# A change to a kernel

A Trainium2 kernel in raw Bass. Each change is traced through the code before it is run; then its result is given, and at the end why.

## The inputs

From the reference program:

~~~python
kernel_name = 'mk_gps_d1_gnn_r8_e6e063'
~~~

The reference program's inputs, by name, type and shape:

~~~text
x: float32 [6250, 256]
src: int32 [100000]
dst: int32 [100000]
L0_gnn_Wb: float32 [3, 256, 128]
L0_gnn_Wc: float32 [3, 256, 128]
L0_gnn_bc: float32 [3, 128]
L0_gnn_conv_bias: float32 [3, 256]
L0_gnn_bn_gamma: float32 [3, 256]
L0_gnn_bn_beta: float32 [3, 256]
L0_gnn_fc_W: float32 [1024, 256]
L0_gnn_fc_b: float32 [256]
L0_mix_w_qkv: float32 [256, 768]
L0_mix_b_qkv: float32 [768]
L0_mix_kln_g: float32 [32]
L0_mix_kln_b: float32 [32]
L0_mix_vln_g: float32 [32]
L0_mix_vln_b: float32 [32]
L0_mix_w1: float32 [256, 256]
L0_mix_b1: float32 [256]
L0_mix_w2: float32 [256, 256]
L0_mix_b2: float32 [256]
L0_ffn_Wr: float32 [256, 8]
L0_ffn_br: float32 [8]
L0_ffn_ln_g: float32 [8, 256]
L0_ffn_ln_b: float32 [8, 256]
L0_ffn_W1: float32 [8, 256, 1024]
L0_ffn_b1: float32 [8, 1024]
L0_ffn_W2: float32 [8, 1024, 256]
L0_ffn_b2: float32 [8, 256]
~~~

## The kernel

This version passes the check below. Parts that the changes do not touch are left out, as marked.

~~~python
import concourse.bass as bass
from concourse import mybir
from contextlib import ExitStack, contextmanager
FP32 = mybir.dt.float32
BF16 = mybir.dt.bfloat16
I32 = mybir.dt.int32
ALU = mybir.AluOpType
ACT = mybir.ActivationFunctionType
AX = mybir.AxisListType.X
N = 6250
E = 100000
C = 256
CH = C // 128
P = 125
NT = N // P
# ... lines 16 to 35 left out
EXPERTS = 8
HID = 1024
BLOCKS = -(-2 * N // 128) + EXPERTS
ROWS = BLOCKS * 128
KH = HID // 128
W2_LO = NT * C // (EXPERTS * C)
class Chain:
    def __init__(self, eng, sem):
        self.eng, self.sem, self.base, self.n = eng, sem, 0, 0
    def link(self, ins):
        self.mark(ins)
        self.wait()
# ... lines 48 to 50 left out
    def wait(self):
        self.eng.wait_ge(self.sem, self.base + self.n)
# ... lines 53 to 62 left out
def loop2(eng, chain, pairs, per, body):
    n0 = chain.n if chain else 0
    body(0, True)
    if chain:
        assert chain.n - n0 == per, ("links of a step", chain.n - n0, per)
    with eng.Fori(1, pairs) as i:
        if chain:
            with chain.loop(i, 1, per):
                body(i, False)
        else:
            body(i, False)
    if chain:
        chain.looped(pairs - 1, per)
def pipelined(eng, chain, pairs, head, tail, per, body):
    def at(i):
        return lambda b, k: 0 <= 2 * i + b + k < 2 * pairs
    for i in range(head):
        body(i, at(i))
    with eng.Fori(head, pairs - tail) as i:
# ... lines 82 to 86 left out
    if chain:
        chain.looped(pairs - head - tail, per)
    for i in range(pairs - tail, pairs):
        body(i, at(i))
def halves_to_mean_var(nc, ch, st, mv, half):
    dve = nc.vector
    ch.link(dve.tensor_tensor(half[:, :], st[:, :, 1], st[:, :, 4], ALU.subtract))
    ch.link(dve.tensor_scalar(half[:, :], half[:, :], 0.5, None, ALU.mult))
    ch.link(dve.tensor_tensor(mv[:, :, 0], st[:, :, 4], half[:, :], ALU.add))
    ch.link(dve.tensor_tensor(half[:, :], half[:, :], half[:, :], ALU.mult))
    ch.link(dve.tensor_tensor(mv[:, :, 1], st[:, :, 2], st[:, :, 5], ALU.add))
    ch.link(dve.scalar_tensor_tensor(mv[:, :, 1], mv[:, :, 1], 1.0 / C, half[:, :], ALU.mult, ALU.add))
def build(nc, a, out):
    def dram(name, shape, dt=FP32):
        return nc.dram_tensor(name, shape, dt, kind="Internal").ap()
    d = dict(
        order=dram("order_d", [NPAD, 4]), rank=dram("rank_d", [NPAD], I32), dinv=dram("dinv_d", [NPAD]),
        srcp=dram("srcp_d", [RUN_ROWS + 64], I32), runs=dram("runs_d", [RUN_ROWS, SLOTS], I32),
        tab=dram("tab_d", [NPAD, TW + 1]), xnt=dram("xnt_d", [NT, 128, CH * P]),
        cw=dram("cw_d", [N, TW]),
        agg=dram("agg_d", [NPAD + SET * NG, 4, TW]), ht=dram("ht_d", [NT, 128, 2 * L * P]),
        xg=dram("xg_d", [ROWS + 128, C]), yg=dram("yg_d", [ROWS, C]), x2=dram("x2_d", [N, C]),
    )
    top = ExitStack()
    @contextmanager
    def phase(tag, clear=False):
        with ExitStack() as c:
            sems = []
            def sb(name, shape, dt=FP32):
                return c.enter_context(nc.sbuf_tensor(f"{tag}_{name}", shape, dt))
            def ps(name, shape=(128, 512), dt=FP32):
                return c.enter_context(nc.psum_tensor(f"{tag}_{name}", list(shape), dt))
            def sm(name, swdge=False):
                if swdge:
                    return top.enter_context(nc.semaphore(f"{tag}_{name}"))
                sems.append(c.enter_context(nc.semaphore(f"{tag}_{name}")))
                return sems[-1]
            with ExitStack() as work:
                yield work, sb, ps, sm
            if clear:
                with nc.Block() as block:
                    @block.sync
                    def _(sp):
                        for s in sems:
                            sp.sem_clear(s)
    with top:
        def keep(stack, name, shape, dt=FP32):
            return stack.enter_context(nc.sbuf_tensor(name, shape, dt))
        ident = keep(top, "ident", [128, 128])
# ... lines 136 to 141 stand in the diff
            xst = keep(nodes, "x_stats", [P, NT, 6])
            with ExitStack() as early:
                mv = keep(early, "mv", [P, NT, 2])
                rstd = keep(early, "rstd", [P, NT])
                kvbd = keep(early, "kvbd", [128, CH, 128])
                rank_t = keep(early, "rank_t", [128, HIST_A], I32)
                node_row = keep(early, "node_row", [128, HIST_A, 4])
                phase_histogram(nc, phase, a, d, ident, x_sb, rank_t, node_row)
                phase_nodes(nc, phase, a, d, ident, x_sb, mv, rstd, kvbd, rank_t, node_row)
                phase_edges(nc, phase, a, d, ident)
                stats = keep(early, "bn_stats", [128, 2 * L, NT, 6])
                phase_conv(nc, phase, a, d, ident, stats)
                phase_mix(nc, phase, a, d, ident, x_sb, mv, rstd, kvbd, stats, xst)
# ... lines 155 to 162 stand in the diff
    W = 16
    PAIRS = COLS // W // 2
    with phase("h", clear=True) as (c, sb, ps, sm):
        dst = sb("dst", [P, COLS], I32)
        hi_i = sb("hi_i", [P, COLS], I32)
        lo_i = sb("lo_i", [P, COLS], I32)
        hi = sb("hi", [P, COLS], BF16)
        lo = sb("lo", [P, COLS], BF16)
        iota_i = sb("iota_i", [P, 128], I32)
        iota = sb("iota", [P, 128], BF16)
        iota_f = sb("iota_f", [HIST_A, BINS])
        one_hi = sb("one_hi", [P, 2, W, HIST_A], BF16)
        diff = sb("diff", [P, 2, W, HIST_A], BF16)
        unit = sb("unit", [P, 1])
        one_lo = sb("one_lo", [P, 2, W, 128], BF16)
        zero_b = sb("zero_b", [P, 128], BF16)
        zero_i = sb("zero_i", [1, 512], I32)
        zero_f = sb("zero_f", [(NPAD - N) // 2, 2 * (TW + 1)])
# ... lines 181 to 188 left out
        bin_i = sb("bin_i", [HIST_A, 128], I32)
# ... lines 190 to 196 left out
        rank_i = sb("rank_i", [HIST_A, 128], I32)
        node_i = sb("node_i", [128, HIST_A], I32)
# ... lines 199 to 202 left out
        s_dst, s_fill, s_pad, s_run, s_gp, s_dve = (sm(n) for n in
            ("dst", "fill", "pad", "run", "gp", "dve"))
# ... lines 205 to 211 left out
        def _(sp):
# ... lines 213 to 222 left out
            sp.dma_start(x_sb[:, :, :], a["x"].rearrange("(p t) c -> p t c", t=NT)).then_inc(s_x, 16)
# ... lines 224 to 231 left out
        def _(pool):
# ... lines 233 to 235 left out
            nc.gpsimd.memset(ident[:, :], 0.0).then_inc(s_gp, 1)
            nc.gpsimd.memset(below[:, :], 1.0).then_inc(s_gp, 1)
            pool.wait_ge(s_gp, 4)
            nc.gpsimd.affine_select(out=ident[:, :], in_=ident[:, :], compare_op=ALU.not_equal, fill=1.0,
                                    base=0, pattern=[[-1, 128]], channel_multiplier=1).then_inc(s_gp, 1)
            nc.gpsimd.affine_select(out=below[:, :], in_=below[:, :], compare_op=ALU.is_gt, fill=0.0,
# ... lines 242 to 247 left out
            pool.dma_start(d["tab"][N:NPAD, :].rearrange("(p r) w -> p (r w)", r=2), zero_f[:, :]).then_inc(s_init, 16)
# ... lines 249 to 263 left out
            loop2(pool, None, PAIRS, 0, differences)
            pool.wait_ge(s_init, 16 * (1 + 4 * (SET * NG // 128)))
        @block.vector
        def _(dve):
# ... lines 268 to 274 left out
            nc.vector.tensor_single_scalar(hi_i[:, :], dst[:, :], 7, op=ALU.logical_shift_right)
# ... lines 276 to 287 left out
            loop2(dve, None, PAIRS, 0, step)
# ... lines 289 to 301 left out
            ch.link(v.tensor_single_scalar(bin_i[:, :], bin_i[:, :], 2, op=ALU.logical_shift_right))
# ... lines 303 to 329 left out
        def _(act):
# ... lines 331 to 340 left out
            loop2(act, None, PAIRS, 0, ones_hi)
# ... lines 342 to 344 left out
        def _(pe):
# ... lines 346 to 354 left out
            loop2(pe, None, PAIRS, 0, step)
# ... lines 356 to 365 left out
            nc.tensor.transpose(p_tr[:, 64:64 + HIST_A], cnt[:, :], ident[0:HIST_A, 0:HIST_A])
            nc.tensor.transpose(p_tr[:, 128:128 + HIST_A], first[:, :], ident[0:HIST_A, 0:HIST_A])
            pe.wait_ge(s_rank, 1)
            nc.tensor.transpose(p_tr[:, 0:HIST_A], rank[:, :], ident[0:HIST_A, 0:HIST_A]).then_inc(s_tr, 1)
def phase_nodes(nc, phase, a, d, ident, x_sb, mv, rstd, kvbd, rank_t, node_row):
    KV = 2 * C
    G = 2 * HEADS
    with phase("n", clear=True) as (c, sb, ps, sm):
# ... lines 374 to 381 left out
        st = sb("st", [P, NT, 6])
# ... lines 383 to 403 left out
        s_sq, s_cen, s_gd, s_gstd, s_nrm, s_kn, s_kva, s_zero, s_din, s_end, s_kvd = (sm(n) for n in
            ("sq", "cen", "gd", "gstd", "nrm", "kn", "kva", "zero", "din", "end", "kvd"))
# ... lines 406 to 412 left out
        tab = d["tab"][0:N, :].rearrange("(p t) w -> p t w", t=NT)
        @block.sync
        def _(sp):
# ... lines 416 to 423 left out
            sp.dma_start(dinv[:, :], d["dinv"][0:N].rearrange("(p t) -> p t", t=NT)).then_inc(s_din, 16)
# ... lines 425 to 436 left out
            loop2(sp, None, NT // 2, 0, step)
# ... lines 438 to 443 left out
        def _(dve):
# ... lines 445 to 447 left out
            with dve.Fori(0, NT) as t:
                nc.vector.bn_stats(st[:, bass.ds(t, 1), :].rearrange("p o s -> p (o s)"),
                                   x_sb[:, bass.ds(t, 1), :].rearrange("p o c -> p (o c)"))
            dve.drain()
            halves_to_mean_var(nc, ch, st, mv, half)
# ... lines 453 to 461 left out
            def normalise(t, b, first):
                if not first:
                    dve.wait_ge(s_tp, t - 1)
                nc.vector.tensor_scalar(xn[:, b, :], x_sb[:, bass.ds(t, 1), :].rearrange("p o c -> p (o c)"),
# ... lines 466 to 506 left out
            for h in range(CH):
                for q in range(4):
                    r = slice(32 * q, 32 * q + 32)
                    nc.vector.tensor_scalar(kvbd[r, h, r], p_kv[r, h * 128 + 32 * q:h * 128 + 32 * q + 32],
                                            1.0 / N, None, ALU.mult)
        @block.gpsimd
        def _(pool):
# ... lines 514 to 542 left out
            loop2(pool, None, NT // 2, 0, step)
# ... lines 544 to 585 left out
        def _(pe):
# ... lines 587 to 594 left out
            def transposes(t, b, first):
# ... lines 596 to 598 left out
                for k in range(CH):
                    last = nc.tensor.transpose(p_t[b][:, k * P:(k + 1) * P], xn[:, b, k * 128:(k + 1) * 128], ident[0:P, 0:P])
# ... lines 601 to 634 left out
def phase_edges(nc, phase, a, d, ident):
    COLS = GROUPS * CHUNKS
    CPI = SET * STEP
    with phase("e", clear=True) as (c, sb, ps, sm):
# ... lines 639 to 645 left out
        start_i = sb("start_i", [128, GROUPS], I32)
        own = sb("own", [128, GROUPS])
        slot_i = sb("slot_i", [128, CHUNKS], I32)
# ... lines 649 to 651 left out
        runs = sb("runs", [128, GROUPS, SLOTS], I32)
        valid = sb("valid", [128, COLS])
        take = sb("take", [128, COLS])
        idx = sb("idx", [128, GROUPS, CHUNKS], I32)
# ... lines 656 to 658 left out
        iters_i = sb("iters_i", [1, SETS], I32)
        iters = sb("iters", [1, SETS])
        upto = sb("upto", [1, SETS])
        base_i = sb("base_i", [1, SETS], I32)
        carry = sb("carry", [1, 1])
        top = sb("top", [1, 4])
        pass_i = sb("pass_i", [1, 1], I32)
        from_i = sb("from_i", [1, SETS], I32)
        set_i = sb("set_i", [1, SETS], I32)
        e2 = sb("e2", [128, NG])
        zero_b = sb("zero_b", [128, TW], BF16)
        ibuf = sb("ibuf", [128, STEP, SET], I32)
# ... lines 671 to 682 left out
        s_ib, s_pe, s_max, s_dg, s_set, s_ev, s_acc, s_pass, s_sum_ld, s_max_ld, s_st, s_sum_used = (sm(n) for n in
            ("ib", "pe", "max", "dg", "set", "ev", "acc", "pass", "sum_ld", "max_ld", "st", "sum_used"))
# ... lines 685 to 688 left out
        def passes(eng):
            eng.wait_ge(s_npass, 1)
            return eng.value_load(pass_i[0:1, 0:1], min_val=1, max_val=E // SLOTS + 2)
        def set_iters(eng, t):
            n = eng.value_load(iters_i[0:1, bass.ds(t, 1)], min_val=1, max_val=CHUNKS // STEP)
            first = eng.value_load(base_i[0:1, bass.ds(t, 1)], min_val=0, max_val=1 << 19)
            return n, first
        @block.sync
        def _(sp):
# ... lines 698 to 701 left out
            def halves(t, buf, r, sem, load):
                for h in range(2):
                    mem = buf[h * NG:(h + 1) * NG, :, :]
                    if load:
# ... lines 706 to 708 left out
            def load(t):
                t = sp.value_load(from_i[0:1, bass.ds(t, 1)], min_val=0, max_val=SETS)
                halves(t, sum_in, 0, s_sum_ld, True)
                halves(t, max_in, 2, s_max_ld, True)
            def store(t, k):
                sp.wait_ge(s_ev, k + 2)
                halves(t, sum_out, 0, s_st, False)
                sp.wait_ge(s_acc, k + 1)
                halves(t, max_out, 2, s_st, False)
                sp.wait_ge(s_st, 64 * (k + 1))
# ... lines 719 to 722 left out
            with sp.Fori(0, n_pass) as p:
                sp.wait_ge(s_from, p + 1)
                sp.nop(nofuse=True)
                load(0)
                with sp.Fori(0, SETS - 1) as t:
# ... lines 728 to 730 left out
                    load(t + 1)
# ... lines 732 to 735 left out
        def _(pool):
# ... lines 737 to 743 left out
            with pool.Fori(0, n_pass) as p:
# ... lines 745 to 752 left out
                with pool.Fori(0, SETS) as t:
                    n, first = set_iters(pool, t)
                    with pool.Fori(0, n) as i:
# ... lines 756 to 769 left out
        def _(dve):
# ... lines 771 to 776 left out
            for h in range(2):
                lanes = slice(h * NG, (h + 1) * NG)
                last = v.tensor_copy(e2[lanes, :], ident[lanes, lanes])
# ... lines 780 to 793 left out
            ch.link(v.reduce_max(top[:, 0:1], row[:, :], axis=AX))
            ch.link(v.tensor_scalar(top[:, 1:2], top[:, 0:1], SLOTS + 0.5, 1.0 / SLOTS, ALU.add, ALU.mult))
            ch.link(v.tensor_copy(pass_i[:, :], top[:, 1:2]))
            ch.link(v.tensor_copy(top[:, 2:3], pass_i[:, :]))
            ch.link(v.tensor_tensor(top[:, 3:4], top[:, 2:3], top[:, 1:2], ALU.is_gt))
            ch.link(v.tensor_tensor(top[:, 2:3], top[:, 2:3], top[:, 3:4], ALU.subtract))
            v.tensor_copy(pass_i[:, :], top[:, 2:3]).then_inc(s_npass, 1)
# ... lines 801 to 810 left out
            with dve.Fori(0, n_pass) as p:
# ... lines 812 to 817 left out
                ch.link(v.tensor_single_scalar(iters_i[:, :], iters_i[:, :], 2, op=ALU.logical_shift_right))
# ... lines 819 to 833 left out
                with dve.Fori(0, SETS) as t:
# ... lines 835 to 840 left out
                    with dve.Fori(0, n) as i:
# ... lines 842 to 859 left out
        def _(act):
# ... lines 861 to 863 left out
            with act.Fori(0, n_pass) as p:
                act.wait_ge(s_table, p + 1)
                act.nop(nofuse=True)
                with act.Fori(0, SETS) as t:
                    k = p * SETS + t
                    n, first = set_iters(act, t)
                    with act.Fori(0, n) as i:
# ... lines 871 to 889 left out
        def _(pe):
            pe.sem_inc(s_pe, CPI)
            pe.wait_ge(s_two, 1)
            for k in range(3):
                nc.tensor.transpose(p_tr[:, k * 128:k * 128 + GROUPS], two[:, k].rearrange("g h l -> g (h l)"),
                                    ident[0:GROUPS, 0:GROUPS])
            nc.tensor.transpose(p_row[0:1, 0:SETS], most[:, :], ident[0:SETS, 0:SETS]).then_inc(s_tr, 1)
            n_pass = passes(pe)
            with pe.Fori(0, n_pass) as p:
                pe.wait_ge(s_table, p + 1)
                pe.nop(nofuse=True)
                with pe.Fori(0, SETS) as t:
# ... lines 902 to 905 left out
                    for q in range(SET):
                        last = nc.tensor.matmul(p_s[q][:, 0:TW], ident[:, :], sum_in[:, q, :], start=True, stop=False)
                    last.then_inc(s_sum_used, 1)
                    with pe.Fori(0, n) as i:
# ... lines 910 to 917 left out
def phase_conv(nc, phase, a, d, ident, stats):
# ... lines 919 to 925 left out
    with phase("c") as (c, sb, ps, sm):
# ... lines 927 to 930 left out
        rank = sb("rank", [P, NT], I32)
        ibuf = sb("ibuf", [P, 2], I32)
# ... lines 933 to 941 left out
        (s_const, s_dve, s_w16, s_w12, s_wa, s_mx, s_pd, s_pp, s_red, s_ps, s_h, s_tp, s_ht, s_st, s_rank,
         s_ib) = (sm(n) for n in
            ("const", "dve", "w16", "w12", "wa", "mx", "pd", "pp", "red", "ps", "h", "tp", "ht", "st", "rank",
# ... lines 945 to 947 left out
        s_out = [sm(f"out{b}") for b in range(2)]
# ... lines 949 to 951 left out
        def product(eng, b, l, r, h0, h1):
            n = h1 - h0
            return eng.tensor_tensor(
# ... lines 955 to 959 left out
        def _(sp):
            for t, name in ((bc, "L0_gnn_bc"), (cb, "L0_gnn_conv_bias")):
                sp.dma_start(t[:, :], a[name].rearrange("(o l) n -> o (l n)", o=1).to_broadcast([P, t.shape[1]])).then_inc(s_const, 16)
            sp.dma_start(rank[:, :], d["rank"][0:N].rearrange("(p t) -> p t", t=NT)).then_inc(s_rank, 16)
            sp.dma_start(dinv[:, :], d["dinv"][0:N].rearrange("(p t) -> p t", t=NT)).then_inc(s_const, 16)
# ... lines 965 to 970 left out
            loop2(sp, None, NT // 2, 0, step)
        @block.scalar
        def _(act):
# ... lines 974 to 982 left out
            def store(t, b, i, first):
                act.wait_ge(s_tp, t + 1)
                if not first:
                    act.wait_ge(s_out[b], 16 * i)
                    act.wait_ge(s_st, t - 1)
# ... lines 988 to 990 left out
                act.dma_start(d["ht"][bass.ds(t, 1)].rearrange("o p c -> (o p) c"), ht[:, b]).then_inc(s_out[b], 16)
# ... lines 992 to 1001 left out
            with act.Fori(1, NT // 2 - 1) as i:
# ... lines 1003 to 1005 left out
            for b in range(2):
                act.wait_ge(s_out[b], 16 * (NT // 2))
        @block.gpsimd
        def _(pool):
# ... lines 1010 to 1035 left out
            with pool.Fori(1, NT // 2 - 1) as i:
# ... lines 1037 to 1039 left out
        def _(dve):
# ... lines 1041 to 1073 left out
            def statistics(t, b):
# ... lines 1075 to 1078 left out
                last.then_inc(s_st, 1)
# ... lines 1080 to 1099 left out
            with dve.Fori(1, NT // 2 - 1) as i:
# ... lines 1101 to 1104 left out
        def _(pe):
            pe.wait_ge(s_const, 48)
            def transposes(t, b, first):
# ... lines 1108 to 1110 left out
                for k in range(H2):
                    last = nc.tensor.transpose(p_h[b][k // 4][:, (k % 4) * P:(k % 4 + 1) * P],
                                               h[:, b, k * 128:(k + 1) * 128], ident[0:P, 0:P])
                last.then_inc(s_tp, 1)
            def sums(t, b, first):
# ... lines 1116 to 1119 left out
                for k in range(K):
                    last = nc.tensor.matmul(p_s[b][0:P, :], ident[0:P, 0:P], prod[:, b, 1:L, :, k, :],
                                            start=k == 0, stop=k == K - 1)
                last.then_inc(s_ps, 1)
            def step(i, first, last=False):
                for b in range(2):
                    t = 2 * i + b
                    if not (first and b == 0):
                        transposes(t - 1, 1 - b, first)
                    sums(t, b, first)
            step(0, True)
            with pe.Fori(1, NT // 2 - 1) as i:
                step(i, False)
            step(NT // 2 - 1, False, True)
            transposes(NT - 1, 1, False)
def phase_mix(nc, phase, a, d, ident, x_sb, mv, rstd, kvbd, stats, xst):
# ... lines 1136 to 1141 stand in the diff
        wq = sb("wq", [128, CH, C])
        w1 = sb("w1", [128, CH, C])
        w2 = sb("w2", [128, CH, C])
        b_q = sb("b_q", [128, CH])
        b1 = sb("b1", [128, CH])
        gam = sb("gam", [128, H2])
        bet = sb("bet", [128, H2])
        fcb = sb("fcb", [P, C])
        b2 = sb("b2", [P, C])
        bmv = sb("bmv", [128, H2, 2])
        bs = sb("bs", [128, H2])
        bb = sb("bb", [128, H2])
        wqt = sb("wqt", [128, CH, C])
        rt = sb("rt", [128, CH, C])
# ... lines 1156 to 1163 left out
        zeros = sb("zeros", [128, ZB * C])
# ... lines 1165 to 1170 left out
        s_z, s_y, s_gp, s_gt, s_o, s_res, s_zero = (sm(n) for n in ("z", "y", "gp", "gt", "o", "res", "zero"))
        s_out = sm("out", swdge=True)
# ... lines 1173 to 1175 left out
        def _(sp):
# ... lines 1177 to 1181 left out
            sp.dma_start(w1[:, :, :], rows128("L0_mix_w1")).then_inc(s_c, 16)
            sp.dma_start(w2[:, :, :], rows128("L0_mix_w2")).then_inc(s_c, 16)
            sp.dma_start(fcw[:, :, :], rows128("L0_gnn_fc_W")).then_inc(s_c, 16)
            for k in range(CH):
# ... lines 1186 to 1189 left out
                sp.dma_start(b1[:, k:k + 1], a["L0_mix_b1"][k * 128:(k + 1) * 128].rearrange("(p o) -> p o", o=1)).then_inc(s_c, 16)
# ... lines 1191 to 1197 left out
            sp.dma_start(b2[:, :], a["L0_mix_b2"].rearrange("(o n) -> o n", o=1).to_broadcast([P, C])).then_inc(s_c, 16)
            def step(i, first):
                for b in range(2):
                    t = 2 * i + b
                    if not first:
                        sp.wait_ge(s_o, t - 1)
                    sp.dma_start(ht[:, b], d["ht"][bass.ds(t, 1)].rearrange("o p c -> (o p) c")).then_inc(s_ld[b], 16)
                    sp.dma_start(xt[:, b], d["xnt"][bass.ds(t, 1)].rearrange("o p c -> (o p) c")).then_inc(s_ld[b], 16)
            loop2(sp, None, NT // 2, 0, step)
        @block.gpsimd
        def _(pool):
            nc.gpsimd.memset(zeros[:, :], 0.0).then_inc(s_zero, 1)
            pool.wait_ge(s_zero, 1)
            for g in range(0, BLOCKS + 1, ZB):
# ... lines 1212 to 1222 stand in the diff
            ch = Chain(dve, s_dve)
            v = nc.vector
            dve.wait_ge(s_c, N_CONST)
            for k in range(H2):
                v.bn_aggr(bmv[:, k, :], stats[:, k, :, :].rearrange("p t s -> p (t s)"))
            ch.link(v.tensor_tensor(fcb[:, :], fcb[:, :], b2[:, :], ALU.add))
            v.tensor_scalar_add(bs[:, :], bmv[:, :, 1], EPS).then_inc(s_bn, 1)
            dve.wait_ge(s_bns, 1)
            ch.link(v.reciprocal(bb[:, :], bs[:, :]))
            ch.link(v.tensor_tensor(bs[:, :], bb[:, :], gam[:, :], ALU.mult))
            ch.link(v.tensor_tensor(bb[:, :], bs[:, :], bmv[:, :, 0], ALU.mult))
            v.tensor_tensor(bb[:, :], bet[:, :], bb[:, :], ALU.subtract).then_inc(s_bn2, 1)
            dve.wait_ge(s_wqt, 1)
            v.tensor_copy(wqt[:, 0, :], p_a[:, 0:C])
# ... lines 1237 to 1239 left out
            v.tensor_tensor(rt[:, 0, 0:128], rt[:, 0, 0:128], ident[:, :], ALU.add)
            v.tensor_tensor(rt[:, 1, 128:C], rt[:, 1, 128:C], ident[:, :], ALU.add).then_inc(s_rtc, 1)
# ... lines 1242 to 1246 left out
            v.tensor_tensor(c1[:, :], p_b[:, 8:8 + CH], b1[:, :], ALU.add).then_inc(s_c1c, 1)
            def step(i, first):
                for b in range(2):
                    t = 2 * i + b
                    dve.wait_ge(s_z, t + 1)
                    v.scalar_tensor_tensor(z[:, b, :], z[:, b, :], SLOPE, z[:, b, :], ALU.mult, ALU.max).then_inc(s_y, 1)
                    xrow = x_sb[:, bass.ds(t, 1), :].rearrange("p o c -> p (o c)")
# ... lines 1254 to 1259 left out
                    v.bn_stats(xst[:, bass.ds(t, 1), :].rearrange("p o s -> p (o s)"), xrow)
            loop2(dve, ch, NT // 2, 2 * 3, step)
        @block.scalar
        def _(act):
# ... lines 1264 to 1282 left out
            loop2(act, None, NT // 2, 0, step)
        @block.tensor
        def _(pe):
            pe.wait_ge(s_c, N_CONST)
            for half in range(CH):
                for k in range(CH):
                    src = wq[:, k, half * 128:(half + 1) * 128]
                    last = nc.tensor.transpose(p_a[:, half * C + k * 128:half * C + (k + 1) * 128], src, ident[:, :])
# ... lines 1291 to 1296 left out
            for k in range(CH):
                for half in range(CH):
                    last = nc.tensor.matmul(p_a[:, k * C:(k + 1) * C], rt[:, half, k * 128:(k + 1) * 128], w1[:, half, :],
# ... lines 1300 to 1305 left out
            for k in range(CH):
                for half in range(CH):
                    last = nc.tensor.matmul(p_b[:, 8 + k:9 + k], w1[:, half, k * 128:(k + 1) * 128], u[:, half:half + 1],
# ... lines 1309 to 1311 left out
            def step(i, first):
                for b in range(2):
# ... lines 1314 to 1317 left out
                    for f in range(CH):
                        for k in range(CH):
                            last = nc.tensor.matmul(p_g[b][:, f * P:(f + 1) * P], m1[:, k, f * 128:(f + 1) * 128],
                                                    xt[:, b, k * P:(k + 1) * P], start=k == 0, stop=k == CH - 1)
                    last.then_inc(s_gp, 1)
                    if not first:
                        pe.wait_ge(s_res, t - 1)
                    for k in range(CH):
                        nc.tensor.matmul(p_o[b][0:P, 0:C], xt[:, b, k * P:(k + 1) * P], fcw[:, k, :], start=k == 0, stop=False)
                    pe.wait_ge(s_y, t + 1)
                    for k in range(H2):
                        nc.tensor.matmul(p_o[b][0:P, 0:C], z[:, b, k * P:(k + 1) * P], fcw[:, CH + k, :], start=False, stop=False)
                    pe.wait_ge(s_gt, t + 1)
                    for k in range(CH):
# ... lines 1332 to 1338 stand in the diff
        wr = sb("wr", [128, CH, X])
        br = sb("br", [P, X])
        half = sb("half", [P, NT])
        mv = sb("mv", [P, NT, 2])
        mv2 = sb("mv2", [P, NT, 2])
        r1 = sb("r1", [P, NT])
        r2 = sb("r2", [P, NT])
        xt = sb("xt", [128, 2, CH * P])
        lg = sb("lg", [P, NT, X])
        lane_i = sb("lane_i", [P, X], I32)
        e_id = sb("e_id", [P, X])
        red = sb("red", [P, NT])
        tsum = sb("tsum", [P, NT])
        top1 = sb("top1", [P, NT])
# ... lines 1353 to 1360 left out
        fill = sb("fill", [P, X])
        fill_i = sb("fill_i", [P, X], I32)
        end = sb("end", [P, X])
        off = sb("off", [P, X])
        blk_i = sb("blk_i", [1, BLOCKS], I32)
        blk_f = sb("blk_f", [1, BLOCKS])
        blk_g = sb("blk_g", [1, BLOCKS, X])
        ibuf = sb("ibuf", [P, 2, 2], I32)
# ... lines 1369 to 1379 left out
        (s_c, s_gp, s_dve, s_var, s_std, s_xo, s_tp, s_xt, s_lp, s_lg, s_var2, s_std2, s_ex, s_exd, s_lane,
         s_cnt, s_pos, s_xe, s_ib, s_keep, s_ln, s_w1, s_w2, s_lt) = (sm(n) for n in
            ("c", "gp", "dve", "var", "std", "xo", "tp", "xt", "lp", "lg", "var2", "std2", "ex", "exd", "lane",
             "cnt", "pos", "xe", "ib", "keep", "ln", "w1", "w2", "lt"))
# ... lines 1384 to 1388 left out
        def _(sp):
# ... lines 1390 to 1394 left out
            for k in range(CH):
                sp.dma_start(w1[:, k, :].rearrange("p (e h) -> p e h", e=X),
                             a["L0_ffn_W1"][:, k * 128:(k + 1) * 128, :].rearrange("e p h -> p e h")).then_inc(s_w1, 16)
            for k in range(W2_LO):
                sp.wait_ge(s_xe, -(-(k + 1) * X * C // C))
                sp.dma_start(w2_lo[:, k, :].rearrange("p (e c) -> p e c", e=X),
# ... lines 1401 to 1403 left out
        def _(pool):
            g = nc.gpsimd
            g.iota(lane_i[:, :], pattern=[[1, X]], base=0, channel_multiplier=0).then_inc(s_gp, 1)
            g.iota(blk_i[:, :], pattern=[[128, BLOCKS]], base=0, channel_multiplier=0).then_inc(s_gp, 1)
            g.memset(lower[:, :], 1.0).then_inc(s_gp, 1)
            pool.wait_ge(s_gp, 3)
            g.affine_select(out=lower[:, :], in_=lower[:, :], compare_op=ALU.is_gt, fill=0.0, base=0,
                            pattern=[[1, P]], channel_multiplier=-1).then_inc(s_gp, 1)
            def keep_tile(i, first):
                for b in range(2):
                    t = 2 * i + b
                    pool.wait_ge(s_xo, t + 1)
                    g.tensor_copy(x_sb[:, bass.ds(t, 1), :].rearrange("p o c -> p (o c)"), xe[:, b, :]).then_inc(s_keep, 1)
            loop2(pool, None, NT // 2, 0, keep_tile)
            pool.wait_ge(s_pos, 1)
            def step(i, first):
                for b in range(2):
# ... lines 1421 to 1423 left out
                    g.tensor_copy(ibuf[:, b, :], pos[:, :, bass.ds(t, 1)].rearrange("p k o -> p (k o)")).then_inc(s_ib, 1)
# ... lines 1425 to 1431 left out
            loop2(pool, None, NT // 2, 0, step)
# ... lines 1433 to 1435 left out
        def _(act):
# ... lines 1437 to 1445 left out
            loop2(act, None, NT // 2, 0, step)
# ... lines 1447 to 1455 left out
            for e in range(X):
                last = nc.scalar.activation(pick_row[:, e, :], ident[0:X, e:e + 1].to_broadcast([X, 128]), ACT.Copy)
            last.then_inc(s_sh, 1)
            for e in range(X):
                for q in range(2):
                    act.wait_ge(s_wp, 2 * e + q + 1)
                    nc.scalar.activation(b1[:, e * HID + q * 512:e * HID + (q + 1) * 512], p_w[q][:, :], ACT.Copy).then_inc(s_wc, 1)
                for k in range(CH):
                    sl = slice(e * HID, (e + 1) * HID)
                    nc.scalar.activation(w1[:, k, sl], w1[:, k, sl], ACT.Copy, scale=lnt[:, 0, CH * e + k:CH * e + k + 1])
        @block.tensor
        def _(pe):
            pe.wait_ge(s_c, 32)
            def transposes(t, b, first):
# ... lines 1470 to 1472 left out
                for k in range(CH):
                    last = nc.tensor.transpose(p_t[b][:, k * P:(k + 1) * P],
                                               xe[:, b, k * 128:(k + 1) * 128], ident[0:P, 0:P])
# ... lines 1476 to 1489 left out
            def bias_rows(e):
                for q in range(2):
# ... lines 1492 to 1494 left out
                    for k in range(CH):
                        nc.tensor.matmul(p_w[q][:, :], shift[:, CH * e + k, :], w1[:, k, e * HID + q * 512:e * HID + (q + 1) * 512],
# ... lines 1497 to 1499 left out
            for j in range(2):
                last = nc.tensor.transpose(p_ln[:, j * 2 * X:(j + 1) * 2 * X], ln[:, j, :], ident[0:2 * X, 0:2 * X])
# ... lines 1502 to 1513 left out
        def _(dve):
# ... lines 1515 to 1517 left out
            halves_to_mean_var(nc, ch, st, mv, half)
# ... lines 1519 to 1524 left out
            def normalise(t, b, first):
# ... lines 1526 to 1528 left out
                v.tensor_scalar(xe[:, b, :], cols(x_sb, t), mv[:, bass.ds(t, 1), 0], r1[:, bass.ds(t, 1)], ALU.subtract, ALU.mult).then_inc(s_xo, 1)
                dve.wait_ge(s_xo, t + 1)
                v.bn_stats(cols(st, t), xe[:, b, :]).then_inc(s_stat, 1)
# ... lines 1532 to 1543 left out
            halves_to_mean_var(nc, ch, st, mv2, half)
# ... lines 1545 to 1559 left out
            for k, top in enumerate((top1, top2)):
                ch.link(v.reduce_max(top[:, :], lg[:, :, :], axis=AX))
                ch.link(v.tensor_tensor(m1[:, :, :], lg[:, :, :], by_token(top[:, :]), ALU.not_equal))
# ... lines 1563 to 1569 left out
            v.tensor_tensor(gate[:, 0, :], top1[:, :], tsum[:, :], ALU.mult)
            v.tensor_tensor(gate[:, 1, :], top2[:, :], tsum[:, :], ALU.mult)
# ... lines 1572 to 1578 left out
            ch.link(v.tensor_scalar(fill[:, :], p_c[0:P, 8:8 + X], 127.0, None, ALU.add))
            ch.link(v.tensor_copy(fill_i[:, :], fill[:, :]))
            ch.link(v.tensor_single_scalar(fill_i[:, :], fill_i[:, :], 7, op=ALU.logical_shift_right))
            ch.link(v.tensor_copy(fill[:, :], fill_i[:, :]))
            ch.link(v.tensor_scalar(fill[:, :], fill[:, :], 128.0, None, ALU.mult))
            ch.link(v.tensor_tensor_scan(end[:, :], ones[:, 0:X], fill[:, :], 0.0, ALU.mult, ALU.add))
            ch.link(v.tensor_tensor(off[:, :], end[:, :], fill[:, :], ALU.subtract))
            ch.link(v.tensor_tensor(off[:, :], off[:, :], p_c[0:P, 0:X], ALU.add))
            ch.link(v.tensor_tensor(off[:, 1:X], off[:, 1:X], run[:, 0:X - 1, NT - 1], ALU.subtract))
            ch.link(v.tensor_tensor(run[:, :, :], run[:, :, :], both[:, :, :], ALU.subtract))
            ch.link(v.tensor_tensor(run[:, :, :], run[:, :, :], off[:, :].unsqueeze(2).to_broadcast([P, X, NT]), ALU.add))
            for k in range(2):
                ch.link(v.tensor_tensor(m1[:, :, :], pick[:, k], run[:, :, :].rearrange("p e t -> p t e"), ALU.mult))
                ch.link(v.reduce_sum(red[:, :], m1[:, :, :], axis=AX))
                last = v.tensor_copy(pos[:, k, :], red[:, :])
                ch.link(last)
            v.memset(half[:, 0:1], 0.0).then_inc(s_pos, 1)
            ch.link(v.tensor_tensor(blk_g[:, :, :], blk_f[:, :].unsqueeze(2).to_broadcast([1, BLOCKS, X]),
                                    end[0:1, :].unsqueeze(1).to_broadcast([1, BLOCKS, X]), ALU.is_ge))
# ... lines 1598 to 1603 stand in the diff
                    t = 2 * i + b
                    if not first:
                        dve.wait_ge(s_sc[b], 32 * i)
# ... lines 1607 to 1613 stand in the diff
        b2 = sb("b2", [128, X * C])
        xin = sb("xin", [128, 2, C])
        xt = sb("xt", [128, 2, C])
        hs = sb("hs", [128, 2, HID])
        ht = sb("ht", [128, HID])
        ys = sb("ys", [128, 2, C])
        p_x = ps("p_x")
        p_y = ps("p_y")
        p_h = [[ps(f"p_h{b}{q}") for q in range(2)] for b in range(2)]
        p_t = [ps(f"p_t{q}") for q in range(2)]
        s_w2, s_b, s_xtp, s_xt, s_h, s_hb, s_ge, s_tp, s_ta, s_tv, s_y, s_ys = (sm(n) for n in
            ("w2", "b", "xtp", "xt", "h", "hb", "ge", "tp", "ta", "tv", "y", "ys"))
        s_x = [sm(f"x{b}") for b in range(2)]
        s_st = [sm(f"st{b}", swdge=True) for b in range(2)]
        block = c.enter_context(nc.Block())
        xg = d["xg"].rearrange("(t p) c -> p t c", p=128)
# ... lines 1630 to 1637 stand in the diff
                for b in range(2):
                    t = 2 * i + b
                    if not first:
                        sp.wait_ge(s_xtp, t - 1)
                    load(t, b)
            step(0, True)
            for k in range(W2_LO, KH):
# ... lines 1645 to 1654 stand in the diff
                for b in range(2):
# ... lines 1656 to 1664 stand in the diff
                pe.wait_ge(s_x[b], 16 * (i + 1))
                for k in range(CH):
                    last = nc.tensor.transpose(p_x[:, k * 128:(k + 1) * 128], xin[:, b, k * 128:(k + 1) * 128], ident[:, :])
                last.then_inc(s_xtp, 1)
            def hidden(t, b, first):
                e = expert(pe, t)
                if not first:
                    pe.wait_ge(s_hb, t - 1)
                pe.wait_ge(s_xt, t + 1)
                for q in range(2):
                    for k in range(CH):
                        last = nc.tensor.matmul(p_h[b][q][:, :], xt[:, b, k * 128:(k + 1) * 128],
                                                w1[:, k, bass.ds(e * HID + q * 512, 512)], start=k == 0, stop=k == CH - 1)
                    last.then_inc(s_h, 1)
            def h_transposed(t, b, first):
                pe.wait_ge(s_ge, t + 1)
                if not first:
                    pe.wait_ge(s_ta, t)
                    pe.wait_ge(s_tv, t)
                for k in range(KH):
                    last = nc.tensor.transpose(p_t[k // 4][:, (k % 4) * 128:(k % 4 + 1) * 128],
                                               hs[:, b, k * 128:(k + 1) * 128], ident[:, :])
                last.then_inc(s_tp, 1)
            def down(t, b, first):
                e = expert(pe, t)
                pe.wait_ge(s_ta, t + 1)
                pe.wait_ge(s_tv, t + 1)
                if not first:
                    pe.wait_ge(s_ys, t)
                for k in range(KH):
                    last = nc.tensor.matmul(p_y[:, 0:C], ht[:, k * 128:(k + 1) * 128],
                                            (w2_lo[:, k] if k < W2_LO else w2_hi[:, k - W2_LO])[:, bass.ds(e * C, C)],
                                            start=k == 0, stop=k == KH - 1)
                last.then_inc(s_y, 1)
            x_transposed(0, 0)
            def step(i, first):
                for b in range(2):
                    t = 2 * i + b
                    if not (first and b == 0):
                        h_transposed(t - 1, 1 - b, first)
                    hidden(t, b, first)
                    x_transposed(i + b, 1 - b)
# ... lines 1707 to 1715 stand in the diff
                act.wait_ge(s_xtp, t + 1)
                nc.scalar.activation(xt[:, b, :], p_x[:, 0:C], ACT.Copy).then_inc(s_xt, 1)
            def h_copy(t):
                act.wait_ge(s_tp, t + 1)
                nc.scalar.activation(ht[:, 0:512], p_t[0][:, :], ACT.Copy).then_inc(s_ta, 1)
            x_copy(0, 0)
            def step(i, first):
                for b in range(2):
                    t = 2 * i + b
                    if not (first and b == 0):
                        if not (first and b == 1):
                            act.wait_ge(s_y, t - 1)
                        h_copy(t - 1)
# ... lines 1729 to 1737 stand in the diff
            dve.wait_ge(s_b, 16)
            def h_copy(t, first):
                dve.wait_ge(s_tp, t + 1)
                if not first:
                    dve.wait_ge(s_y, t)
                v.tensor_copy(ht[:, 512:], p_t[1][:, :]).then_inc(s_tv, 1)
            def result(t, b, i, first):
                e = expert(dve, t)
                dve.wait_ge(s_y, t + 1)
                if not first:
                    dve.wait_ge(s_st[b], 16 * i)
                v.tensor_tensor(ys[:, b, :], p_y[:, 0:C], b2[:, bass.ds(e * C, C)], ALU.add).then_inc(s_ys, 1)
            def step(i, first):
                for b in range(2):
                    t = 2 * i + b
                    if not (first and b == 0):
                        h_copy(t - 1, first)
                    e = expert(dve, t)
                    if not first:
                        dve.wait_ge(s_tp, t - 1)
                    for q in range(2):
                        dve.wait_ge(s_h, 2 * t + (q + 1))
                        last = v.tensor_tensor(hs[:, b, q * 512:(q + 1) * 512], p_h[b][q][:, :],
                                               b1[:, bass.ds(e * HID + q * 512, 512)], ALU.add)
# ... lines 1762 to 1770 stand in the diff
    BUFS = 5
    with phase("o") as (c, sb, ps, sm):
        x2 = sb("x2", [P, NT, C])
        ibuf = sb("ibuf", [P, BUFS, 2], I32)
        y = sb("y", [P, BUFS, 2, C])
        s_ib, s_one, s_out, s_done = (sm(n) for n in ("ib", "one", "out", "done"))
        s_x = [sm(f"x{j}") for j in range(PIECES)]
        s_y = [sm(f"y{b}", swdge=True) for b in range(BUFS)]
        block = c.enter_context(nc.Block())
        @block.sync
        def _(sp):
            for j in range(PIECES):
                tiles = slice(j * PT, (j + 1) * PT)
                sp.dma_start(x2[:, tiles, :], d["x2"].rearrange("(p t) c -> p t c", t=NT)[:, tiles, :]).then_inc(s_x[j], 16)
            for j in range(PIECES):
                tiles = slice(j * PT, (j + 1) * PT)
                sp.wait_ge(s_out, (j + 1) * PT)
# ... lines 1788 to 1790 left out
        def _(pool):
            def step(i, first):
                for b in range(BUFS):
                    t = BUFS * i + b
                    if not first:
                        pool.wait_ge(s_out, t - BUFS + 1)
                    nc.gpsimd.tensor_copy(ibuf[:, b, :], pos[:, :, bass.ds(t, 1)].rearrange("p k o -> p (k o)")).then_inc(s_ib, 1)
                    pool.wait_ge(s_ib, t + 1)
                    pool.nop(nofuse=True)
                    for k in range(2):
                        nc.gpsimd.indirect_dma_start(out=y[:, b, k, :], out_offset=None, in_=d["yg"][:, :],
                                                     in_offset=bass.IndirectOffsetOnAxis(ap=ibuf[:, b, k:k + 1], axis=0)).then_inc(s_y[b], 16)
            loop2(pool, None, NT // BUFS, 0, step)
        @block.vector
        def _(dve):
            def step(i):
                for b in range(BUFS):
                    t = BUFS * i + b
                    row = x2[:, bass.ds(t, 1), :].rearrange("p o c -> p (o c)")
                    dve.wait_ge(s_y[b], 32 * (i + 1))
                    nc.vector.scalar_tensor_tensor(row, y[:, b, 0, :], gate[:, 0, bass.ds(t, 1)], row, ALU.mult, ALU.add).then_inc(s_one, 1)
                    dve.wait_ge(s_one, t + 1)
                    nc.vector.scalar_tensor_tensor(row, y[:, b, 1, :], gate[:, 1, bass.ds(t, 1)], row, ALU.mult, ALU.add).then_inc(s_out, 1)
            for j in range(PIECES):
                dve.wait_ge(s_x[j], 16)
                with dve.Fori(j * PT // BUFS, (j + 1) * PT // BUFS) as i:
# ... lines 1817 to 1822 left out
def kernel(**inputs):
# ... lines 1824 to 1833 left out
    out = nc.dram_tensor("out_0", (N, C), _mybir.dt.float32, kind="ExternalOutput").ap()
    build(nc, args, out)
    result = _run(nc, [arrays], core_ids=[0])
    return result.results[0]["out_0"]
~~~

## The check

Each version is built for the chip and then run in the instruction-level simulator with its race detector on. The run must end, and the outputs must be finite and agree with the reference within bounds. A version can fail by a data race, a semaphore race, a deadlock, NaN or inf, wrong values, a read of memory that it has not written, or a refusal by the build. The simulator fills memory that was never written with NaN and refuses most reads of bytes that still belong to an earlier tile.

## Change 1, to the kernel above

~~~diff
--- before.py
+++ after.py
@@ -136,6 +136,7 @@
         pos = keep(top, "pos", [P, 2, NT], I32)
         gate = keep(top, "gate", [P, 2, NT])
         blk = keep(top, "blk", [1, BLOCKS], I32)
+        pairs = keep(top, "pairs", [1, 1], I32)
         with ExitStack() as nodes:
             x_mem = keep(nodes, "x_mem", [128, NT * C])
             x_sb = x_mem[0:P, :].rearrange("p (t c) -> p t c", c=C)
@@ -155,8 +156,8 @@
             w1 = keep(nodes, "w1", [128, CH, EXPERTS * HID])
             b1 = keep(nodes, "b1", [128, EXPERTS * HID])
             w2_lo = x_mem[:, 0:W2_LO * EXPERTS * C].rearrange("p (k n) -> p k n", k=W2_LO)
-            phase_route(nc, phase, a, d, ident, x_sb, xst, pos, gate, blk, w1, b1, w2_lo)
-            phase_experts(nc, phase, a, d, ident, blk, w1, b1, w2_lo)
+            phase_route(nc, phase, a, d, ident, x_sb, xst, pos, gate, blk, pairs, w1, b1, w2_lo)
+            phase_experts(nc, phase, a, d, ident, blk, pairs, w1, b1, w2_lo)
         phase_combine(nc, phase, d, out, pos, gate)
 def phase_histogram(nc, phase, a, d, ident, x_sb, rank_t, node_row):
     COLS = E // P
@@ -1136,6 +1137,7 @@
     H2 = 2 * L
     KF = 2 + H2
     ZB = 4
+    YG = 2 * N // 128
     XB = 10
     with phase("m") as (c, sb, ps, sm):
         fcw = sb("fcw", [128, KF, C])
@@ -1212,11 +1214,15 @@
                 n = min(ZB, BLOCKS + 1 - g)
                 pool.dma_start(d["xg"][g * 128:(g + n) * 128, :].rearrange("(p r) c -> p (r c)", p=128),
                                zeros[:, 0:n * C]).then_inc(s_out, 16)
+            for g in range(YG, BLOCKS, ZB):
+                n = min(ZB, BLOCKS - g)
+                pool.dma_start(d["yg"][g * 128:(g + n) * 128, :].rearrange("(p r) c -> p (r c)", p=128),
+                               zeros[:, 0:n * C]).then_inc(s_out, 16)
             for j in range(0, NT, XB):
                 pool.wait_ge(s_res, j + XB)
                 pool.dma_start(d["x2"].rearrange("(p t) c -> p t c", t=NT)[:, j:j + XB, :],
                                x_sb[:, j:j + XB, :]).then_inc(s_out, 16)
-            pool.wait_ge(s_out, 16 * (-(-(BLOCKS + 1) // ZB) + NT // XB))
+            pool.wait_ge(s_out, 16 * (-(-(BLOCKS + 1) // ZB) - (YG - BLOCKS) // ZB + NT // XB))
         N_CONST = 16 * (5 + 2 * 5 + 2 * H2 + 2)
         @block.vector
         def _(dve):
@@ -1332,7 +1338,7 @@
                         last = nc.tensor.matmul(p_o[b][0:P, 0:C], gt[:, b, k * P:(k + 1) * P], w2[:, k, :], start=False, stop=k == CH - 1)
                     last.then_inc(s_o, 1)
             loop2(pe, None, NT // 2, 0, step)
-def phase_route(nc, phase, a, d, ident, x_sb, st, pos, gate, blk, w1, b1, w2_lo):
+def phase_route(nc, phase, a, d, ident, x_sb, st, pos, gate, blk, pairs, w1, b1, w2_lo):
     X = EXPERTS
     T8 = NT * X
     with phase("r") as (c, sb, ps, sm):
@@ -1598,6 +1604,9 @@
             ch.link(v.reduce_sum(blk_f[:, :], blk_g[:, :, :], axis=AX))
             ch.link(v.tensor_scalar(blk_f[:, :], blk_f[:, :], float(X - 1), None, ALU.min))
             ch.link(v.tensor_copy(blk[:, :], blk_f[:, :]))
+            ch.link(v.tensor_scalar(fill[0:1, 0:1], end[0:1, X - 1:X], -1.0, None, ALU.add))
+            ch.link(v.tensor_copy(pairs[:, :], fill[0:1, 0:1]))
+            ch.link(v.tensor_single_scalar(pairs[:, :], pairs[:, :], 8, op=ALU.logical_shift_right))
             dve.wait_ge(s_keep, NT)
             def norm(i, first):
                 for b in range(2):
@@ -1607,7 +1616,7 @@
                     v.tensor_scalar(xe[:, b, :], cols(x_sb, t), mv2[:, bass.ds(t, 1), 0], r2[:, bass.ds(t, 1)],
                                     ALU.subtract, ALU.mult).then_inc(s_xe, 1)
             loop2(dve, None, NT // 2, 0, norm)
-def phase_experts(nc, phase, a, d, ident, blk, w1, b1, w2_lo):
+def phase_experts(nc, phase, a, d, ident, blk, pairs, w1, b1, w2_lo):
     X = EXPERTS
     with phase("f") as (c, sb, ps, sm):
         w2_hi = sb("w2_hi", [128, KH - W2_LO, X * C])
@@ -1630,8 +1639,11 @@
         yg = d["yg"].rearrange("(t p) c -> p t c", p=128)
         def expert(eng, t):
             return eng.value_load(blk[0:1, bass.ds(t, 1)], min_val=0, max_val=X - 1)
+        def last_pair(eng):
+            return eng.value_load(pairs[0:1, 0:1], min_val=1, max_val=BLOCKS // 2 - 1)
         @block.sync
         def _(sp):
+            m = last_pair(sp)
             def load(t, b):
                 sp.dma_start(xin[:, b, :], xg[:, bass.ds(t, 1), :].rearrange("p o c -> p (o c)")).then_inc(s_x[b], 16)
             def step(i, first):
@@ -1645,10 +1657,10 @@
                 sp.dma_start(w2_hi[:, k - W2_LO, :].rearrange("p (e c) -> p e c", e=X),
                              a["L0_ffn_W2"][:, k * 128:(k + 1) * 128, :].rearrange("e p c -> p e c")).then_inc(s_w2, 16)
             sp.dma_start(b2[:, :], a["L0_ffn_b2"].rearrange("(o e) h -> o (e h)", o=1).to_broadcast([128, X * C])).then_inc(s_b, 16)
-            with sp.Fori(1, BLOCKS // 2) as i:
+            with sp.Fori(1, m + 1) as i:
                 step(i, False)
-            sp.wait_ge(s_xtp, BLOCKS - 1)
-            load(BLOCKS, 0)
+            sp.wait_ge(s_xtp, 2 * m + 1)
+            load(2 * m + 2, 0)
         @block.gpsimd
         def _(pool):
             def step(i, first):
@@ -1656,9 +1668,10 @@
                     t = 2 * i + b
                     pool.wait_ge(s_ys, t + 1)
                     pool.dma_start(yg[:, bass.ds(t, 1), :].rearrange("p o c -> p (o c)"), ys[:, b, :]).then_inc(s_st[b], 16)
-            loop2(pool, None, BLOCKS // 2, 0, step)
+            m = last_pair(pool)
+            loop2(pool, None, m + 1, 0, step)
             for b in range(2):
-                pool.wait_ge(s_st[b], 16 * (BLOCKS // 2))
+                pool.wait_ge(s_st[b], 16 * m + 16)
         @block.tensor
         def _(pe):
             def x_transposed(i, b):
@@ -1707,9 +1720,10 @@
                     if not (first and b == 0):
                         down(t - 1, 1 - b, first)
             pe.wait_ge(s_w2, 16 * (KH - W2_LO))
-            loop2(pe, None, BLOCKS // 2, 0, step)
-            h_transposed(BLOCKS - 1, 1, False)
-            down(BLOCKS - 1, 1, False)
+            m = last_pair(pe)
+            loop2(pe, None, m + 1, 0, step)
+            h_transposed(2 * m + 1, 1, False)
+            down(2 * m + 1, 1, False)
         @block.scalar
         def _(act):
             def x_copy(t, b):
@@ -1729,9 +1743,10 @@
                     x_copy(t + 1, 1 - b)
                     act.wait_ge(s_hb, t + 1)
                     nc.scalar.activation(hs[:, b, :], hs[:, b, :], ACT.Gelu).then_inc(s_ge, 1)
-            loop2(act, None, BLOCKS // 2, 0, step)
-            act.wait_ge(s_y, BLOCKS - 1)
-            h_copy(BLOCKS - 1)
+            m = last_pair(act)
+            loop2(act, None, m + 1, 0, step)
+            act.wait_ge(s_y, 2 * m + 1)
+            h_copy(2 * m + 1)
         @block.vector
         def _(dve):
             v = nc.vector
@@ -1762,9 +1777,10 @@
                     last.then_inc(s_hb, 1)
                     if not (first and b == 0):
                         result(t - 1, 1 - b, i + b - 1 if not first else 0, first)
-            loop2(dve, None, BLOCKS // 2, 0, step)
-            h_copy(BLOCKS - 1, False)
-            result(BLOCKS - 1, 1, BLOCKS // 2 - 1, False)
+            m = last_pair(dve)
+            loop2(dve, None, m + 1, 0, step)
+            h_copy(2 * m + 1, False)
+            result(2 * m + 1, 1, m, False)
 def phase_combine(nc, phase, d, out, pos, gate):
     PT = 10
     PIECES = NT // PT
~~~

### Trace

1. The diff, hunk by hunk.
 - `pairs` [1,1] I32 is kept on `top`, 4 bytes of a partition; it is passed to `phase_route` and `phase_experts`.
 - `phase_mix`: `YG = 2 * N // 128`; new zero writes to `d["yg"]` from `zeros` on the gpsimd queue, and a new total for `s_out`.
 - `phase_route`, vector: three links that write `fill[0:1,0:1]` and `pairs`.
 - `phase_experts`: each engine loads `m` from `pairs`; loop bounds, tail indices and final waits change from BLOCKS // 2 to `m + 1`.

2. Constants. N = 6250, so 2N = 12500. BLOCKS = -(-12500 // 128) + 8 = 98 + 8 = 106, BLOCKS // 2 = 53, ROWS = 13568. YG = 12500 // 128 = 97. NT = 50, XB = 10, ZB = 4.

3. The zero fill of `yg`. `range(97, 106, 4)` gives g = 97, 101, 105 with n = 4, 4, 1, so three DMAs. The last covers rows 105*128 to 106*128 = 13568, the end of `yg` [ROWS, C]. The source width n*C matches r*c, since n*128 rows over p = 128 give r = n. Memory reads `zeros` after `pool.wait_ge(s_zero, 1)`. Is the wait total right? `-(YG - BLOCKS) // ZB` parses in Python as `- ((YG - BLOCKS) // ZB)` or `(-(…)) // ZB`? In the expression `A - (YG - BLOCKS) // ZB`, the minus is binary, so it subtracts (-9) // 4 = -3, adding 3. The total is 27 (ceil of 107/4) + 3 + 5 = 35 DMAs, 560. The three loops issue 27 + 3 + 5 = 35. The count closes exactly.

4. Which `yg` rows are read by the combine? `phase_combine` gathers from `d["yg"][:, :]` at `pos`. Rows of blocks past the used ones are now only zeroed. Positions lie under `end[X-1]`, whose blocks are all processed if 2(m+1) blocks cover it. Is the fill itself needed? Blocks from 2m+2 upward are not stored; the zero fill starts at 97, and the used count is at least ceil(12500/128) = 98 blocks, so every unstored block is at 98 or above and is zeroed. `yg` therefore has bytes written everywhere.

5. Order between the zero writes and the later store to `yg`. The pool waits for `s_out` 560 before `phase_mix` ends, and `s_out` sums all DMAs, so the full value means all have landed. `s_out` is `swdge=True`, on `top`; the Trainium skill (DMA page) says the full increment means the data has landed. The pool's stores in `phase_experts` come later on the same engine. The earlier intermediate waits in that loop are on `s_res`, not on `s_out`, so no partial count of a shared semaphore is used. That closes it.

6. The value of `pairs`. `end` is [P, X], a scan of `fill`, and `end[0:1, X-1:X]` is the total padded rows, a multiple of 128, T = 128*B. `fill` is then overwritten in one element. Are there later readers of `fill`? `off = end - fill` precedes, with links between; no printed line after reads the old value of `fill`. The value T - 1 is exact in fp32 (under 2^24), is copied to I32, and is shifted by 8: floor((128B - 1)/256) = floor((B-1)/2) in block terms. With B = 98: 12543 >> 8 = 48, m = 48, and 2(m+1) = 98 blocks. With B = 99: 12671 >> 8 = 49, 100 blocks. With B = 105: 13439 >> 8 = 52, 106 blocks. Maximum B: the sum of ceil(c/128) is at most floor((12500 + 8*127)/128) = floor(13516/128) = 105, so m is at most 52 = BLOCKS // 2 - 1, the `max_val`. Minimum is 48, above `min_val=1`.

7. Operands of those links. `tensor_scalar` with immediates on SBUF at partition 0; `tensor_copy` fp32 to I32, as `pass_i` and `fill_i` do; a shift in place on I32 as `fill_i` and `iters_i` have. `ch.link` marks and waits after each instruction, so each same-engine read after write is ordered. Does a link shift other counts? `Chain` keeps its own `n`, and the following `loop2(dve, None, …)` passes no chain, so no per-step assertion or fixed count is touched. A foreign wait on `s_dve` would have to be in an unprinted line; extra increments after such a point would only come later. The last three links sit after `s_pos`, so earlier waits are not disturbed.

8. Who orders the `pairs` write against the loads in the next phase? `phase_route` opens its own block and ends before `phase_experts` opens its block. `blk` is handed over the same way: `expert(eng, t)` loads `blk`, last written by a link in the same place on dve, on all engines that use it. But pool and sync had no load of `blk` visible. For the block boundary to cover the others it must be a join of all engines; the sync load `xin` of `xg` and the vector's `w2_lo` reads also rely on it across engines. `pairs` is written and waited for by dve's chain before dve runs `norm` and leaves the block, so the write is complete when dve reaches the boundary. The pool's load is its first instruction of the block apart from the definition, and it is likewise behind the boundary.

9. Sync side. `step(0, True)` loads blocks 0, 1; `Fori(1, m+1)` covers 2 to 2m+1. Then `wait_ge(s_xtp, 2*m + 1)` and `load(2m+2, 0)`. At m = 52 that is block 106, the former `load(BLOCKS, 0)`; `xg` has ROWS + 128 rows, so tile 106 exists. At m = 48 it is block 98, zeroed and perhaps scattered. The last load overwrites `xin[:, 0]`, whose last reader is the transpose of block 2m, the (2m+1)-th `s_xtp`. The wait suits.

10. Tensor side. Step m runs `x_transposed(m + b, 1 - b)`: for b = 1 it waits `s_x[0] >= 16*(m+2)`. `s_x[0]` gets m + 1 loads plus the tail one: m + 2. Satisfied. `s_x[1]` is waited to 16*(m+1), with m + 1 loads. The loop leaves `s_xtp` at 1 + 2(m+1). Tail: `h_transposed(2m+1, 1, False)` waits `s_ge >= 2m+2`, `s_ta`, `s_tv >= 2m+1`; `down(2m+1)` waits `s_ta`, `s_tv >= 2m+2`, `s_ys >= 2m+1`. `expert` with 2m+1 indexes a plain expression, as `t - 1` did inside the loop; the maximum 105 is in `blk`.

11. Scalar and vector tails. Scalar: `x_copy(2m+2)` in the last step needs `s_xtp >= 2m+3`, which the 2m+3 transposes meet. Then `s_y >= 2m+1`, `h_copy(2m+1)` needs `s_tp >= 2m+2`. Vector: `result(2m+1, 1, m, False)` waits `s_y >= 2m+2` and `s_st[1] >= 16*m`, the original form with i = 52. Inside the loop `result(t-1, 1-b, i+b-1)` is unchanged. Pool: `s_st[b]` receives m + 1 stores and is waited to 16*m + 16. Equal.

12. `loop2` with a register: `body(0, True)`, then `eng.Fori(1, pairs)` with `pairs = m + 1`, and with `chain` None `looped` is not called. `passes` and `pool.Fori(0, n_pass)` show a loaded value as a bound, and `wait_ge(s_st, 64 * (k + 1))` with k from `p * SETS + t` shows register expressions in waits. The bound `m + 1` is an expression on a loaded value, as are `first`-based values. Register counts of the engines cannot be formed from the text; one value is added per engine.

13. Leftover rows: blocks at 2m+2 and above have `blk` entries unused; the extra block inside the last pair (odd B) is processed from zeroed `xg`, finite, and no `pos` names it. End-of-phase waits on `s_y` and `s_ys` are all met.

14. Forecast. The riskiest new access is the gather from `yg`, whose last blocks may no longer be stored; positions lie under `end[X-1]`, in stored blocks, and the zero fill from block 97 with the exact 560 wait leaves the others zeroed, since at least 98 blocks are always stored. The `pairs` handover rests on the block boundary that `blk` also uses. No fault stands; the remaining doubt is the builder's treatment of register bounds.

Verdict before the run: it passes the check (chance of passing: 86 in 100).

### Result

The version passed the check.

## Why change 1 passed

A near version was refused by the build:

~~~text
negative_wait: it waits on a semaphore against a negative constant, or a register that may be negative, for which a chip waits for ever: leave such a wait out: ['Activation_tmp_5122', 'DVE_tmp_5348', 'DVE_tmp_5368', 'PE_tmp_4990', 'SP_tmp_4509']
~~~

From that version to this one (the hunks that bear on the fault; 2 others are left out):

~~~diff
--- before.py
+++ after.py
@@ -1600,5 +1605,5 @@
             ch.link(v.tensor_scalar(blk_f[:, :], blk_f[:, :], float(X - 1), None, ALU.min))
             ch.link(v.tensor_copy(blk[:, :], blk_f[:, :]))
-            ch.link(v.tensor_scalar(fill[0:1, 0:1], end[0:1, X - 1:X], 255.0, None, ALU.add))
+            ch.link(v.tensor_scalar(fill[0:1, 0:1], end[0:1, X - 1:X], -1.0, None, ALU.add))
             ch.link(v.tensor_copy(pairs[:, :], fill[0:1, 0:1]))
             ch.link(v.tensor_single_scalar(pairs[:, :], pairs[:, :], 8, op=ALU.logical_shift_right))
@@ -1635,9 +1640,9 @@
         def expert(eng, t):
             return eng.value_load(blk[0:1, bass.ds(t, 1)], min_val=0, max_val=X - 1)
-        def pair_count(eng):
-            return eng.value_load(pairs[0:1, 0:1], min_val=2 * N // 256, max_val=BLOCKS // 2)
+        def last_pair(eng):
+            return eng.value_load(pairs[0:1, 0:1], min_val=1, max_val=BLOCKS // 2 - 1)
         @block.sync
         def _(sp):
-            n = pair_count(sp)
+            m = last_pair(sp)
             def load(t, b):
                 sp.dma_start(xin[:, b, :], xg[:, bass.ds(t, 1), :].rearrange("p o c -> p (o c)")).then_inc(s_x[b], 16)
@@ -1653,8 +1658,8 @@
                              a["L0_ffn_W2"][:, k * 128:(k + 1) * 128, :].rearrange("e p c -> p e c")).then_inc(s_w2, 16)
             sp.dma_start(b2[:, :], a["L0_ffn_b2"].rearrange("(o e) h -> o (e h)", o=1).to_broadcast([128, X * C])).then_inc(s_b, 16)
-            with sp.Fori(1, n) as i:
+            with sp.Fori(1, m + 1) as i:
                 step(i, False)
-            sp.wait_ge(s_xtp, 2 * n - 1)
-            load(2 * n, 0)
+            sp.wait_ge(s_xtp, 2 * m + 1)
+            load(2 * m + 2, 0)
         @block.gpsimd
         def _(pool):
@@ -1664,8 +1669,8 @@
                     pool.wait_ge(s_ys, t + 1)
                     pool.dma_start(yg[:, bass.ds(t, 1), :].rearrange("p o c -> p (o c)"), ys[:, b, :]).then_inc(s_st[b], 16)
-            n = pair_count(pool)
-            loop2(pool, None, n, 0, step)
+            m = last_pair(pool)
+            loop2(pool, None, m + 1, 0, step)
             for b in range(2):
-                pool.wait_ge(s_st[b], 16 * n)
+                pool.wait_ge(s_st[b], 16 * m + 16)
         @block.tensor
         def _(pe):
@@ -1716,8 +1721,8 @@
                         down(t - 1, 1 - b, first)
             pe.wait_ge(s_w2, 16 * (KH - W2_LO))
-            n = pair_count(pe)
-            loop2(pe, None, n, 0, step)
-            h_transposed(2 * n - 1, 1, False)
-            down(2 * n - 1, 1, False)
+            m = last_pair(pe)
+            loop2(pe, None, m + 1, 0, step)
+            h_transposed(2 * m + 1, 1, False)
+            down(2 * m + 1, 1, False)
         @block.scalar
         def _(act):
@@ -1739,8 +1744,8 @@
                     act.wait_ge(s_hb, t + 1)
                     nc.scalar.activation(hs[:, b, :], hs[:, b, :], ACT.Gelu).then_inc(s_ge, 1)
-            n = pair_count(act)
-            loop2(act, None, n, 0, step)
-            act.wait_ge(s_y, 2 * n - 1)
-            h_copy(2 * n - 1)
+            m = last_pair(act)
+            loop2(act, None, m + 1, 0, step)
+            act.wait_ge(s_y, 2 * m + 1)
+            h_copy(2 * m + 1)
         @block.vector
         def _(dve):
@@ -1773,8 +1778,8 @@
                     if not (first and b == 0):
                         result(t - 1, 1 - b, i + b - 1 if not first else 0, first)
-            n = pair_count(dve)
-            loop2(dve, None, n, 0, step)
-            h_copy(2 * n - 1, False)
-            result(2 * n - 1, 1, n - 1, False)
+            m = last_pair(dve)
+            loop2(dve, None, m + 1, 0, step)
+            h_copy(2 * m + 1, False)
+            result(2 * m + 1, 1, m, False)
 def phase_combine(nc, phase, d, out, pos, gate):
     PT = 10
~~~

The easiest place to break was the tail of each engine in `phase_experts`, where a register value becomes a wait target. The rule comes from the message: a wait against "a register that may be negative" is refused, because a chip would wait for ever.

The near version subtracted: `sp.wait_ge(s_xtp, 2 * n - 1)`, `act.wait_ge(s_y, 2 * n - 1)`, tensor `h_transposed(2 * n - 1, 1, False)` and `down`, vector `h_copy(2 * n - 1, False)` and `result(2 * n - 1, 1, n - 1, False)`, which waits 16 * (n - 1). That makes one distinct subtracted value each on SP, Activation and PE and two on DVE, likely the five ids. Pool waited on `16 * n` and is not listed.

The real n was at least 12799 >> 8 = 49, and `min_val` was 48, so none was truly negative; the declared bound did not satisfy the check.

This version loads m = n - 1, made by the `-1.0` link, so the same targets read `2 * m + 1`, `16 * m` and `16 * m + 16`, with nothing subtracted. The counts are unchanged: m is 48 to 52, giving 98 to 106 blocks. The hunk offsets put five more lines above the links in this version, which fits a near version without the `yg` zero fill; what that alone would do is not run. Here its 3 DMAs are counted in 27 + 3 + 5 = 35, awaited at 560.

The trace in hindsight. Steps 6 and 9 to 11 decided it: the range of m and the tail targets, each reached by the counts. They did not ask whether the build could see a target as negative, the near version's fault; step 14 left register bounds as a doubt, which the pass settles.

Step 8 is false in "the vector's `w2_lo` reads": `down` reads `w2_lo` on the tensor engine. Step 9 is false in "zeroed and perhaps scattered" for block 98 at m = 48: the used blocks end at 2m + 1 = 97, so block 98 is only zeroed.

Step 7's reading of `ch.link` rests on the left-out `mark`; step 8's block join rests on builder behaviour that is not printed.

To carry over. When a loop bound becomes a loaded register, check each wait target derived from it for subtraction: a declared minimum of 48 did not save `2 * n - 1` here, while loading the smaller value and adding passed.
